# A change to a kernel

A Trainium2 kernel in raw Bass. Each change is traced through the code before it is run; then its result is given, and at the end why.

## The inputs

From the reference program:

~~~python
kernel_name = 'mk_macaron_d1_jaxref_r8_8a7b65'
~~~

The reference program's inputs, by name, type and shape:

~~~text
L0_attn_x: float32 [8, 512, 128]
L0_attn_miu_x: float32 [1, 1, 128]
L0_attn_lambda_: float32 [5, 1, 1, 128]
L0_attn_A_lora: float32 [128, 160]
L0_attn_B_lora: float32 [5, 32, 128]
L0_attn_td_miu: float32 [1, 1, 128]
L0_attn_td_A: float32 [128, 64]
L0_attn_td_B: float32 [64, 128]
L0_attn_u: float32 [2, 64]
L0_attn_Wr: float32 [128, 128]
L0_attn_Wk: float32 [128, 128]
L0_attn_Wv: float32 [128, 128]
L0_attn_Wg: float32 [128, 128]
L0_attn_Wo: float32 [128, 128]
L0_attn_gn_gamma: float32 [128]
L0_attn_gn_beta: float32 [128]
L0_ffn_ln1_w: float32 [128]
L0_ffn_ln1_b: float32 [128]
L0_ffn_w_qkv: float32 [128, 384]
L0_ffn_w_proj: float32 [128, 128]
L0_ffn_ln2_w: float32 [128]
L0_ffn_ln2_b: float32 [128]
L0_ffn_gate_w: float32 [128, 8]
L0_ffn_gate_b: float32 [8]
L0_ffn_w1: float32 [8, 128, 512]
L0_ffn_w2: float32 [8, 512, 128]
~~~

## The kernel

This version passes the check below. Parts that the changes do not touch are left out, as marked.

~~~python
from contextlib import ExitStack
import concourse.bass as bass
from concourse import mybir
F32 = mybir.dt.float32
BF16 = mybir.dt.bfloat16
I32 = mybir.dt.int32
ALU = mybir.AluOpType
ACT = mybir.ActivationFunctionType
AX_X = mybir.AxisListType.X
ds = bass.ds
P = 128
B, T = 8, 512
TOK = B * T
NT = TOK // P
TPB = T // P
# ... lines 16 to 21 stand in the diff
HALF = 64
MAXROW = HALF - SPLITS
STACK = HALF
VW = 32
E, HID = 8, 512
HC = HID // P
SLOTS = TOK // P + E
EPS = 1e-5
RING = 4
SL = 8
ST = NT // SL
SW = ST * P
LATE = 24
def own(nc, name):
    return f"{name}_{nc.next_id()}"
class Phase(ExitStack):
    def __init__(self, nc):
        super().__init__()
        self.nc, self.semaphores = nc, []
    def semaphore(self, name):
        self.semaphores.append(self.nc.alloc_semaphore(own(self.nc, name)))
        return self.semaphores[-1]
    def __exit__(self, *failure):
        if failure[0] is None:
            self.nc.clear_and_free_semaphores(self.semaphores)
# ... lines 47 to 49 left out
    for sem, value in waits:
        eng.wait_ge(sem, value)
    eng.sem_inc(passed, 1)
def pipeline(eng, count, stages, step, unroll=2):
    peeled = -(-(stages + stages % 2 + 2) // unroll) * unroll
    for j in range(peeled):
        step(j, j % unroll, lambda k, j=j: j >= k)
    with eng.Fori(peeled // unroll, count // unroll) as turn:
        for i in range(unroll):
            step(unroll * turn + i, i, lambda k: True)
    for j in range(count, count + stages):
        step(j, j % unroll, lambda k, j=j: j - k < count)
def after(eng, sem, j, back=0, per=1):
    if not isinstance(j, int) or j - back >= 0:
        eng.wait_ge(sem, (j - back + 1) * per)
def after_same_parity(eng, sem, j, i, back=0, per=16):
    if not isinstance(j, int) or j - back >= 0:
        eng.wait_ge(sem, (j - back - i) * (per // 2) + per)
class LayerNorm:
    def __init__(self, nc, ctx, name, tiles, eps, width=P, bufs=1):
        self.nc, self.tiles, self.eps, self.width, self.bufs = nc, tiles, eps, width, bufs
        def sb(what, shape, dt=F32):
            return ctx.enter_context(nc.sbuf_tensor(own(nc, f"{name}_{what}"), shape, dt))
        self.total, self.mean = sb("total", [P, tiles]), sb("mean", [P, tiles])
        self.square_sum, self.power = sb("square_sum", [P, tiles]), sb("power", [P, tiles])
        self.square = sb("square", [P, tiles, width])
        self.var, self.rstd = sb("var", [P, bufs, tiles]), sb("rstd", [P, bufs, tiles])
        self.centered = [sb(f"centered{i}", [P, tiles, width]) for i in range(bufs)]
        def sem(what):
            return ctx.semaphore(f"{name}_{what}")
        self.passed = sem("passed")
        self.mean_step, self.sum_step, self.pool_step = sem("mean_step"), sem("sum_step"), sem("pool_step")
        self.is_centered, self.is_squared = sem("is_centered"), sem("is_squared")
        self.var_ready, self.done = sem("var_ready"), sem("done")
# ... lines 84 to 128 left out
def load_constants(nc, ctx, d, x_all, padding, xs):
    s = {}
    def sb(name, shape, dt=F32):
        s[name] = ctx.enter_context(nc.sbuf_tensor(own(nc, name), shape, dt))
        return s[name]
    def column(name):
        return d["L0_ffn_" + name].rearrange("(c a) -> c a", a=1)
    first = [(sb("ident", [P, P]), d["ident"]), (sb("w_qkv", [P, 3 * P]), d["w_qkv"]),
# ... lines 137 to 161 left out
    loaded, rest_loaded = ctx.semaphore("constants_loaded"), ctx.semaphore("rest_loaded")
    s["padding"] = padding
    s["x_loaded"] = [ctx.semaphore("x_loaded0"), ctx.semaphore("x_loaded1")]
    cast = ctx.semaphore("ident_cast")
    zeros_set, zeroed = ctx.semaphore("zeros_set"), ctx.semaphore("zeroed")
    x_slices = slices_of(d["L0_attn_x"])
    def load_rest(sp):
        with sp.Fori(1, SL // 2) as pair:
            for i in range(2):
                sp.wait_ge(s["x_loaded"][i], 16 * pair)
                here = ds((2 * pair + i) * ST, ST)
                sp.dma_start(x_all[:, here, :], x_slices[:, here, :]).then_inc(s["x_loaded"][i], 16)
    def load_late(sp, part):
# ... lines 175 to 182 left out
        elif part <= E + 4:
            f = part - E - 1
            at = slice(f * LORA, (f + 1) * LORA)
            sp.dma_start(s["B_lora"][at, f, :], d[a + "B_lora"][f]).then_inc(rest_loaded, 16)
# ... lines 187 to 189 left out
    with nc.Block() as block:
        @block.sync
        def _(sp):
            for dst, src in first:
                sp.dma_start(dst[:], src).then_inc(loaded, 16)
            for i in range(2):
                here = slice(i * ST, (i + 1) * ST)
                sp.dma_start(x_all[:, here, :], x_slices[:, here, :]).then_inc(s["x_loaded"][i], 16)
            sp.wait_ge(loaded, 16 * len(first))
            sp.wait_ge(zeros_set, 3)
        @block.vector
        def _(vec):
            vec.wait_ge(loaded, 16 * len(first))
            nc.vector.memset(s["ones"][:], 1.0).then_inc(cast, 1)
            vec.wait_ge(cast, 1)
        @block.gpsimd
        def _(pool):
            nc.gpsimd.memset(s["B_lora"][:], 0.0).then_inc(zeros_set, 1)
# ... lines 208 to 214 stand in the diff
        sems = []
        def sem(name):
            x = ctx.semaphore(name)
            sems.append(x)
            return x
        def sbs(name, shape, dt=F32):
            return [sb(f"{name}{i}", shape, dt) for i in range(2)]
        def sem(name):
            return ctx.semaphore(name)
        stats, moments = sb("stats", [P, ST, 6]), sbs("moments", [P, ST, 2])
        spread, scales, power = sbs("spread", [P, 2, ST]), sbs("scales", [P, 2, ST]), sb("power", [P, 2, ST])
        stats_made, moments_made, spread_made, scales_made, normed = (
            sem("stats_made"), sem("moments_made"), sem("spread_made"), sem("scales_made"), sem("normed"))
        power_set = sem("power_set")
        zn, hT = sbs("zn", [P, ST, P]), sbs("hT", [P, SW])
        parts = {k: sbs(k + "_parts", [P, SPLITS, SW], F32R) for k in "qk"}
        ones_set, turned, h_ready = sem("ones_set"), sem("turned"), sem("h_ready")
        made = {k: sem(k + "_made") for k in "qkv"}
# ... lines 233 to 238 stand in the diff
            def _(sp):
                def step(j, i, present):
                    o = 1 - i
                    if present(3):
                        for k, dram in (("q", qd), ("k", kd)):
# ... lines 244 to 249 stand in the diff
                for k in "qk":
                    for i in range(2):
                        sp.wait_ge(stored[k][i], 16 * SL // 2)
            @block.vector
            def _(vec):
                v = nc.vector
                def moments_of(j, i):
                    after(vec, moments_made, j, 1)
                    for q in range(ST):
                        v.bn_stats(stats[:, q, :], x_all[:, j * ST + q, :] if isinstance(j, int)
                                   else x_all[:, ds(j * ST + q, 1), :].rearrange("p a c -> p (a c)")).then_inc(stats_made, 1)
# ... lines 261 to 266 left out
                    after(vec, scales_made, j, 2)
# ... lines 268 to 270 left out
                def norm(j, i):
                    vec.wait_ge(scales_made, j + 1)
                    after(vec, turned, j, 2)
                    for q in range(ST):
                        x = x_all[:, ds(j * ST + q, 1), :].rearrange("p a c -> p (a c)")
                        z = z_all[:, ds(j * ST + q, 1), :].rearrange("p a c -> p (a c)")
# ... lines 277 to 281 left out
                def step(j, i, present):
                    o = 1 - i
                    if present(0):
                        if load is not None:
                            after_same_parity(vec, s["x_loaded"][i], j, i)
                        moments_of(j, i)
                    if present(1):
                        norm(j - 1, o)
                    if present(3):
                        for k in "qk":
                            after(vec, high[k], j, 3)
                            v.tensor_tensor(parts[k][o][:, 1, :], psX[k][o], parts[k][o][:, 0, :].bitcast(F32),
                                            ALU.subtract).then_inc(low[k], 1)
                pipeline(vec, SL, 3, step)
            @block.scalar
            def _(act):
                a = nc.scalar
                def step(j, i, present):
                    o = 1 - i
                    if present(3):
                        for k in "qk":
                            after(act, made[k], j, 3)
                            after_same_parity(act, stored[k][o], j - 3, o, 2)
                            a.activation(parts[k][o][:, 0, :], psX[k][o], ACT.Copy).then_inc(high[k], 1)
                    if present(2):
                        after(act, turned, j, 2)
                        after(act, made["v"], j, 4)
                        a.activation(hT[i][:], psT[i], ACT.Identity, bias=s["ln1_b"][:, 0:1],
                                     scale=s["ln1_w"][:, 0:1]).then_inc(h_ready, 1)
                    if present(3):
                        after(act, made["v"], j, 3)
                        if isinstance(j, int) and j == 3:
                            act.wait_ge(ones_set, 1)
                        a.activation(v_all[:, ds((j - 3) * ST, ST), :, 0:DK],
                                     psV[o].rearrange("p (t h d) -> p t h d", h=H, d=DK), ACT.Copy).then_inc(v_kept, 1)
                pipeline(act, SL, 3, step)
            @block.gpsimd
            def _(pool):
                g = nc.gpsimd
                def step(j, i, present):
                    if present(0):
# ... lines 323 to 328 stand in the diff
                pipeline(pool, SL, 0, step)
            @block.tensor
            def _(pe):
                t = nc.tensor
                def step(j, i, present):
                    o = 1 - i
                    if present(3):
                        after(pe, h_ready, j, 3)
                        for m, k in enumerate("qk"):
                            after(pe, low[k], j, 5)
                            t.matmul(psX[k][o], s["w_qkv"][:, m * P:(m + 1) * P], hT[o][:],
                                     start=True, stop=True).then_inc(made[k], 1)
                        after(pe, v_kept, j, 5)
                        for q in range(ST):
                            last = t.matmul(psV[o][:, q * P:(q + 1) * P], hT[o][:, q * P:(q + 1) * P],
                                            s["w_qkv"][:, 2 * P:], start=True, stop=True)
                        last.then_inc(made["v"], 1)
                    if present(2):
                        after(pe, normed, j, 2)
                        for q in range(ST):
# ... lines 349 to 364 stand in the diff
        neg_wide = sb("neg_wide", [P, P], F32R)
        neg_parts = neg_wide[:, 0:NMAX].rearrange("p (e a m) -> p e a m", e=2, a=SPLITS)
        max_rows = [sb(f"max_rows{i}", [P, P], F32R) for i in range(2)]
# ... lines 368 to 375 stand in the diff
        e_ready, e_read = sem("e_ready"), sem("e_read")
        pv_unit = sem("pv_unit")
        split_step, split_done, rows_turned, rows_kept, rows_placed = (
            sem("split_step"), sem("split_done"), sem("rows_turned"), sem("rows_kept"), sem("rows_placed"))
# ... lines 380 to 382 left out
        RINGS, FIRST_RING = 3, 4
# ... lines 384 to 387 left out
        RING = []
# ... lines 389 to 396 left out
        def ring(*user):
            return ps[:, FIRST_RING + RING.index(user) % RINGS, :]
        def half(h):
            return slice(HALF * (h % 2), HALF * (h % 2) + STACK)
        def score_rows(h):
            return slice(HALF * (h % 2), HALF * (h % 2) + MAXROW)
# ... lines 403 to 406 left out
                for g in range(NG):
                    step(b, g, False, False)
            for g in range(NG):
                step(B - 1, g, False, True)
# ... lines 411 to 428 stand in the diff
                        at, rows = HALF * e + MAXROW, SPLITS * PAIRS * TPB
                        sp.dma_start(qs[g][at:at + SPLITS, :, :].bitcast(F32),
                                     max_rows[i][e * rows:(e + 1) * rows, :].bitcast(F32)).then_inc(rows_placed, 16)
                def step(b, g, first, last):
                    G = NG * b + g
                    if not (last and g == NG - 1):
# ... lines 435 to 443 stand in the diff
                else:
                    for b in range(B):
                        for g in range(NG):
                            step(b, g, b == 0, b == B - 1)
                            if 0 < b < B - 1:
                                load[1](sp, NG * (b - 1) + g)
                    load[2](sp)
# ... lines 451 to 465 stand in the diff
                    g_.tensor_copy(vs[g][:, :, :, 0:DK + 1],
                                   v_all[:, ds(b * TPB, TPB), g * GROUP:(g + 1) * GROUP, :]).then_inc(v_staged, 1)
                def split_max(i, group):
                    m = maxima[i][:].rearrange("p e h q -> p e (h q)")
                    turned = [] if isinstance(group, int) and group == 0 else [(rows_turned, group)]
                    wait_apart(pool, pool_passed, (s_read, 8 * group + 8), *turned)
                    g_.tensor_copy(neg_parts[:, :, 0, :], m).then_inc(split_step, 1)
                    wait_apart(pool, pool_passed, (split_step, group + 1))
                    g_.tensor_tensor(neg_parts[:, :, 1, :], m, neg_parts[:, :, 0, :].bitcast(F32),
                                     ALU.subtract).then_inc(split_done, 1)
                def normalize(b, g, count):
                    pool.wait_ge(o_copied, count)
                    g_.tensor_tensor(inv[:], o_rows[:, :, :, DK], minus_one[:], ALU.pow).then_inc(inv_ready, 1)
                    wait_apart(pool, pool_passed, (inv_ready, count))
# ... lines 480 to 486 stand in the diff
                split_max(1, 1)
                def step(b, g, first, last):
                    if not first or g > 0:
                        bb, gg = (b, g - 1) if g else (b - 1, NG - 1)
                        if not last or g == 0:
                            pool.wait_ge(pv_unit, TPB * (NG * b + g))
                            stage(bb + 1, gg)
                        normalize(bb, gg, NG * b + g)
                    if not (last and g >= NG - 2):
                        split_max(g % 2, NG * b + g + 2)
# ... lines 497 to 499 left out
            def _(pe):
                t = nc.tensor
                def score(g, u, h, count):
                    if h % 2 == 0 and not (isinstance(count, int) and count < 2):
                        pe.wait_ge(s_read, count - 1)
                    mm = t.matmul(psS[:, h, :], qs[g][score_rows(h), h // 2, u * P:(u + 1) * P],
                                  ks[g][score_rows(h), h // 2, :], start=True, stop=True)
                    if h % 2:
                        mm.then_inc(s_ready, 1)
                def ring_free(b, g, first, last, *user):
                    G = NG * b + g
                    at = RING.index(user) - RINGS
                    if at < 0 and first and g == 0:
                        return
                    if at >= 0 and RING[at] == ("o",) and first and g == 0:
                        at -= RINGS
                    if at >= 0 and RING[at] == ("m",) and last and g == NG - 1:
                        at -= RINGS
                    group = G if at >= 0 else G - 1
                    before = RING[at]
                    if before[0] == "e":
                        pe.wait_ge(e_read, GROUP * TPB * group + GROUP * before[1] + before[2] + 1)
# ... lines 522 to 525 left out
                def exponent(b, g, first, last, u, n):
                    h = E_ORDER[n]
                    ring_free(b, g, first, last, "e", u, n)
                    t.matmul(ring("e", u, n), ks[g][half(h), h // 2, u * P:(u + 1) * P], qs[g][half(h), h // 2, :],
                             start=True, stop=True).then_inc(e_ready, 1)
                def pv(g, u, unit, part):
                    if part == 0:
                        pe.wait_ge(e_read, 4 * unit + 4)
                    here = slice(part * T // 2, (part + 1) * T // 2)
                    for h in range(GROUP):
                        last = t.matmul(psO[VW * h:VW * (h + 1), here], vs[g][:, u, h, :], probs[u % 2][:, h, here],
# ... lines 537 to 539 left out
                def turn_max(count):
                    pe.wait_ge(split_done, count)
                    t.transpose(ring("m")[:, 0:P], neg_wide[:].bitcast(F32), s["ident"][:]).then_inc(rows_turned, 1)
                def turn_o(count):
                    pe.wait_ge(o_kept, count)
# ... lines 545 to 561 stand in the diff
                    g2, b2 = (g + 2) % NG, (b if g < 2 else b + 1)
                    for u in range(TPB):
                        if u == 0:
                            pe.wait_ge(rows_placed, PLACED * (G + 1))
                            if ahead:
                                pe.wait_ge(loaded[g2], PER_LOAD * (b2 + 1))
# ... lines 568 to 571 left out
                        def values(part):
                            if u > 0:
                                if u == 1 and part == 0:
                                    pe.wait_ge(v_staged, G + 1)
                                    if not (first and g == 0):
                                        pe.wait_ge(o_kept, G)
                                pv(g, u - 1, unit - 1, part)
                            elif not (first and g == 0):
                                pv((g - 1) % NG, TPB - 1, unit - 1, part)
                        ahead_score(0)
                        exponent(b, g, first, last, u, 0)
                        ahead_score(1)
                        exponent(b, g, first, last, u, 1)
# ... lines 585 to 587 left out
                        exponent(b, g, first, last, u, 2)
# ... lines 589 to 604 left out
            def _(act):
                a = nc.scalar
                def keep_rows(i, count):
                    act.wait_ge(rows_turned, count)
                    if not (isinstance(count, int) and count < 3):
                        act.wait_ge(rows_placed, PLACED * (count - 2))
                    a.activation(max_rows[i][0:NMAX, :], ring("m")[0:NMAX, 0:P], ACT.Copy).then_inc(rows_kept, 1)
                def keep_o(count):
                    act.wait_ge(pv_unit, TPB * count)
                    if not (isinstance(count, int) and count < 2):
                        act.wait_ge(o_turned, count - 1)
                    a.activation(oT[:], psO, ACT.Copy).then_inc(o_kept, 1)
                def copy_o(count):
                    act.wait_ge(o_turned, count)
                    if not (isinstance(count, int) and count == 1):
                        act.wait_ge(o_done, count - 1)
                    a.activation(o_rows[:], ring("o").rearrange("p (q h w) -> p q h w", q=TPB, h=GROUP)[:, :, :, 0:DK + 1],
                                 ACT.Copy).then_inc(o_copied, 1)
                keep_rows(0, 1)
                def step(b, g, first, last):
                    G = NG * b + g
                    for u in range(TPB):
                        unit = TPB * G + u
                        if u == 1 and not (first and g == 0):
                            keep_o(G)
                        if u == 1 and not (last and g == NG - 1):
                            keep_rows((g + 1) % 2, G + 2)
                        if u == 2 and not (first and g == 0):
                            copy_o(G)
                        for n, h in enumerate(E_ORDER):
                            act.wait_ge(e_ready, 4 * unit + n + 1)
                            if n == 0 and not (first and g == 0 and u < 2):
                                act.wait_ge(pv_unit, unit - 1)
                            a.activation(probs[u % 2][:, h, :], ring("e", u, n), ACT.Exp,
                                         scale=float(DK) ** -0.5).then_inc(e_read, 1)
                bodies(act, step)
                keep_o(NG * B)
                copy_o(NG * B)
# ... lines 643 to 651 stand in the diff
                        vec.wait_ge(split_done, group - 1)
                    v.tensor_reduce(maxima[i][:, :, pair, u:u + 1], psS[:, 2 * pair:2 * pair + 2, :], AX_X,
                                    ALU.max, negate=True).then_inc(s_read, 1)
                for i in range(2):
                    for u in range(TPB):
                        for pair in range(PAIRS):
                            reduce_pair(i, u, pair, i)
                def step(b, g, first, last):
                    G = NG * b + g
                    ahead = not (last and g >= NG - 2)
                    for u in range(TPB):
                        if ahead:
                            for pair in range(PAIRS):
                                reduce_pair(g % 2, u, pair, G + 2)
                bodies(vec, step)
class Count:
    def __init__(self, sem):
        self.sem, self.n = sem, 0
# ... lines 670 to 673 left out
def project_phase(nc, ps, s, x_all, z_all, rows, expert, first_row, xs):
    with Phase(nc) as ctx:
        def sb(name, shape, dt=F32):
            return ctx.enter_context(nc.sbuf_tensor(own(nc, name), shape, dt))
        def sem(name):
            return ctx.semaphore(name)
        def sbs(name, shape, dt=F32):
# ... lines 681 to 686 left out
        index, base = sb("index", [P, E]), sb("base", [P, E])
# ... lines 688 to 706 left out
        with nc.Block() as block:
            @block.sync
            def _(sp):
                sp.wait_ge(pads_ready, 1)
                for e in range(E):
                    row = sp.value_load(pad_row[0:1, e:e + 1], min_val=0, max_val=E * (TOK + P) - P)
                    sp.dma_start(xs[ds(row, P), :], s["padding"][:, 0, :]).then_inc(padded, 16)
# ... lines 714 to 766 left out
            def _(act):
                a = nc.scalar
                a.activation(rows[:, :, P:], s["token"][:].unsqueeze(2), ACT.Copy).then_inc(numbered, 1)
# ... lines 770 to 783 left out
            def _(vec):
# ... lines 785 to 844 left out
                def first(done):
# ... lines 846 to 852 left out
                def places(j):
# ... lines 854 to 859 left out
                    added = steps.mark(v.tensor_tensor(place[:], r[:, 0:ST * E].rearrange("p (t e) -> p t e", e=E),
# ... lines 861 to 906 left out
                vec.wait_ge(ranks_read, SL)
                v.tensor_copy(pad_row[:], counted[:]).then_inc(pads_ready, 1)
                done = steps.mark(v.tensor_tensor(total[:], counted[:], base[:], ALU.subtract))
                vec.wait_ge(vector_step, done)
                done = steps.mark(v.tensor_tensor(above[:], total[:].unsqueeze(2).broadcast_to([P, E, NT]),
# ... lines 912 to 918 left out
                done = steps.mark(v.tensor_tensor(over[:], c[:, 0:SLOTS].unsqueeze(2).broadcast_to([P, SLOTS, E]),
# ... lines 920 to 924 left out
                done = steps.mark(v.tensor_tensor(over[:], over[:], delta[:].unsqueeze(1).broadcast_to([P, SLOTS, E]), ALU.mult))
# ... lines 926 to 928 left out
                done = steps.mark(v.scalar_tensor_tensor(first_row[:], c[:, 0:SLOTS], float(P), row_f[:], ALU.mult, ALU.add))
                vec.wait_ge(vector_step, done)
            @block.gpsimd
            def _(pool):
                g = nc.gpsimd
                def scatter(j):
                    pool.wait_ge(normed, j + 1)
                    pool.wait_ge(placed, j + 1)
                    for i in range(j * ST, (j + 1) * ST):
                        pool.indirect_dma_start(xs, bass.IndirectOffsetOnAxis(ap=slot[:, i:i + 1], axis=0),
                                                rows[:, i, :], None).then_inc(scattered, 16)
# ... lines 940 to 953 left out
def expert_phase(nc, ps, s, expert, first_row, xs, ys):
    with Phase(nc) as ctx:
        def sb(name, shape, dt=F32):
            return [ctx.enter_context(nc.sbuf_tensor(own(nc, f"{name}{i}"), shape, dt)) for i in range(2)]
        def sem(name):
            return ctx.semaphore(name)
# ... lines 960 to 969 left out
        with nc.Block() as block:
            @block.sync
            def _(sp):
                def load(j, i):
                    row = sp.value_load(first_row[0:1, ds(j, 1)], min_val=0, max_val=E * (TOK + P) + (SLOTS - NT - 1) * P)
                    sp.dma_start(xt[i][:], xs[ds(row, P), :]).then_inc(x_loaded[i], 16)
# ... lines 976 to 1013 left out
                def step(j, i, present):
                    i %= 2
                    o = 1 - i
                    if present(0):
                        after(act, x_turned, j, 0)
                        after(act, first_done, j, 2)
                        a.activation(xT[i][:], psX[i][:, 0:P], ACT.Identity, bias=s["ln2_b"][:, 0:1],
                                     scale=s["ln2_w"][:, 0:1]).then_inc(xT_kept, 1)
                    if present(1):
                        after(act, first_done, j, 1)
                        after(act, second_done, j, 3)
                        a.activation(hidT[o][:].rearrange("p c t -> p (c t)"), psH[o], ACT.Gelu_apprx_tanh).then_inc(hidT_kept, 1)
                pipeline(act, SLOTS, 2, step, unroll=RING)
            @block.vector
            def _(vec):
                v = nc.vector
                def step(j, slot, present):
                    out_slot = (slot - 2) % RING
                    i = slot % 2
                    if present(0):
                        first_expert = vec.value_load(expert[0:1, ds(j, 1)], min_val=0, max_val=E - 1)
                        after(vec, first_done, j, 2)
                        v.tensor_copy(w1_now[i][:].unsqueeze(1), s["w1"][:, ds(first_expert, 1), :]).then_inc(w1_staged, 1)
                    if present(2):
                        after(vec, second_done, j, 2)
                        if not isinstance(j, int) or j >= 2 + RING:
                            vec.wait_ge(y_stored[out_slot], (16 // RING) * (j - 2 - out_slot))
                        v.tensor_copy(yt[out_slot][:], psY[i][:, 0:P]).then_inc(y_kept, 1)
                pipeline(vec, SLOTS, 2, step, unroll=RING)
            @block.gpsimd
            def _(pool):
                def step(j, slot, present):
                    if present(1):
                        tile, at = j - 1, (slot - 1) % RING
                        waits = [(x_loaded[at], (16 // RING) * (tile - at) + 16)]
                        if not isinstance(j, int) or tile >= RING:
                            waits.append((y_stored[at], (16 // RING) * (tile - at)))
                        wait_apart(pool, passed, *waits)
                        nc.gpsimd.tensor_copy(number[at][:], xt[at][:, P:]).then_inc(numbered, 1)
                    if present(2):
                        out_slot = (slot - 2) % RING
                        wait_apart(pool, passed, (y_kept, j - 1), (numbered, j - 1))
                        pool.indirect_dma_start(ys, bass.IndirectOffsetOnAxis(ap=number[out_slot][:], axis=0), yt[out_slot][:], None,
                                                bounds_check=TOK - 1, oob_is_err=False).then_inc(y_stored[out_slot], 16)
# ... lines 1058 to 1060 left out
def combine_phase(nc, x_all, y_all, ys, out):
    with Phase(nc) as ctx:
        y_loaded = [ctx.semaphore(f"y_loaded{j}") for j in range(SL)]
        added, stored = ctx.semaphore("added"), ctx.semaphore("stored")
        slices = [slice(j * ST, (j + 1) * ST) for j in range(SL)]
        with nc.Block() as block:
            @block.sync
            def _(sp):
                for j, here in enumerate(slices):
                    sp.dma_start(y_all[:, here, :], tiles_of(ys)[:, here, :]).then_inc(y_loaded[j], 16)
# ... lines 1071 to 1077 left out
            def _(act):
                for j, here in enumerate(slices):
                    act.wait_ge(added, j + 1)
                    act.dma_start(slices_of(out)[:, here, :], x_all[:, here, :]).then_inc(stored, 16)
                act.wait_ge(stored, 16 * SL)
def load_outputs(sp, y_all, ys, y_loaded):
    def step(j, i, present):
        here = ds(j * ST, ST)
        after_same_parity(sp, y_loaded[i], j, i, 2)
        sp.dma_start(y_all[:, here, :], tiles_of(ys)[:, here, :]).then_inc(y_loaded[i], 16)
    pipeline(sp, SL, 0, step)
class Signal:
    def __init__(self, nc, ctx, name, per=1):
        self.sem, self.per = ctx.semaphore(name), per
    def wait(self, eng, b, k=None):
        eng.wait_ge(self.sem, self.per * b + (self.per if k is None else k) + 1)
    def at(self, b, k=None):
# ... lines 1095 to 1099 left out
LORA = 32
NH, HS = 2, 64
BLOCK = 32
# ... lines 1103 to 1105 left out
def turn_phase(nc, ps, s, x_all, y_all, ys, zT):
    with Phase(nc) as ctx:
        ln = LayerNorm(nc, ctx, "lnr", ST, EPS, bufs=2)
        normed = [ctx.enter_context(nc.sbuf_tensor(own(nc, f"r_normed{i}"), [P, ST, P], F32)) for i in range(2)]
        y_loaded = [ctx.semaphore(f"y_loaded{i}") for i in range(2)]
        added, turned, kept, zero = (ctx.semaphore(n) for n in ("added", "r_turned", "r_kept", "r_zero"))
        with nc.Block() as block:
# ... lines 1113 to 1117 left out
                def step(j, i, present):
                    o = 1 - i
                    if present(0):
                        x = x_all[:, ds(j * ST, ST), :]
                        after_same_parity(vec, y_loaded[i], j, i)
                        nc.vector.scalar_tensor_tensor(x, y_all[:, ds(j * ST, ST), :], 0.5, x, ALU.mult,
                                                       ALU.add).then_inc(added, 1)
                        wait_apart(vec, ln.passed, (added, j + 1))
                        ln.center(vec, j, x, i)
                    if present(1):
                        after(vec, turned, j, 3)
                        ln.scale_on_vector(vec, j - 1, normed[o][:], o)
                    if present(0):
                        ln.variance(vec, j, i)
                pipeline(vec, SL, 1, step)
            @block.scalar
            def _(act):
                def step(j, i, present):
                    o = 1 - i
                    if present(0):
                        ln.squares(act, j, i)
                    if present(1):
                        after(act, turned, j, 1)
                        nc.scalar.activation(zT[:, ds(j - 1, 1), 1:], ps[:, o:o + 1, :], ACT.Copy).then_inc(kept, 1)
# ... lines 1142 to 1146 left out
                def step(j, i, present):
                    ln.power_(pool, j, i)
# ... lines 1149 to 1151 left out
                def step(j, i, present):
                    if present(0):
                        ln.wait_done(pe, j)
                        after(pe, kept, j, 2)
                        for q in range(ST):
                            last = nc.tensor.transpose(ps[:, i, q * P:(q + 1) * P], normed[i][:, q, :], s["ident"][:])
                        last.then_inc(turned, 1)
                pipeline(pe, SL, 0, step)
def recurrence_phase(nc, ps, s, x_all, zT):
    with Phase(nc) as ctx:
        def sb(name, shape, dt=F32):
            return ctx.enter_context(nc.sbuf_tensor(own(nc, "r_" + name), shape, dt))
        def two(name, shape, dt=F32):
# ... lines 1165 to 1170 left out
        passed = {e: ctx.semaphore("r_passed_" + e) for e in ("vec", "pool", "pe")}
# ... lines 1172 to 1219 left out
        started, halved = ctx.semaphore("r_started"), ctx.semaphore("r_halved")
# ... lines 1221 to 1238 left out
        with nc.Block() as block:
            @block.vector
            def _(vec):
# ... lines 1242 to 1310 left out
                def scan_state(b, i):
                    kv_made.wait(vec, b)
                    for c in range(1, TPB):
                        for h in range(NH):
                            at = slice(h * HS, (h + 1) * HS)
                            kv = ps[at, KV_BANK, (c - 1) * P + h * HS:(c - 1) * P + (h + 1) * HS]
                            n = 2 * (c - 1) + h
                            if c == 1:
                                v.tensor_copy(state[0][at, at], kv).then_inc(state_step.sem, 1)
# ... lines 1320 to 1342 left out
                def keep_level(b, l):
                    wait_apart(vec, passed["vec"], level_made.at(b, l + 1), level_kept.at(b, l), near_kept.at(b, 0))
# ... lines 1345 to 1353 left out
            def _(pool):
                g = nc.gpsimd
                users = (td_made, k_made, v_made, r_made, g_made)
                def mix_mixed(f):
                    def part(b, i):
                        x = zT[:, ds(b, 1), 1:].rearrange("p a t -> p (a t)")
                        wait_apart(pool, passed["pool"], shift_ready.at(b, f + 1), users[f].at(b, 0))
# ... lines 1361 to 1389 left out
            def _(act):
# ... lines 1391 to 1439 left out
                def scan_keys(b, i):
# ... lines 1441 to 1447 left out
                    for at, to in ((slice(0, 32), slice(32, 64)), (slice(64, 96), slice(96, 128)), (slice(0, 64), slice(64, 128))):
                        a.activation(aT[at, :, :, to], far[at, :, :, to], ACT.Copy).then_inc(far_kept.sem, 1)
                    level_kept.wait(act, b)
                    for q in range(P // BLOCK):
                        at = slice(q * BLOCK, (q + 1) * BLOCK)
                        a.activation(aT[at, :, :, at], diag[at, :, :, :], ACT.Copy).then_inc(near_kept.sem, 1)
# ... lines 1454 to 1458 left out
            def _(pe):
                t = nc.tensor
                def project(b, bank, weights, f, made, rows=P):
                    mixed_ready.wait(pe, b, f + 1)
                    t.matmul(ps[0:rows, bank, :], weights, mixed[f][:], start=True, stop=True).then_inc(made.sem, 1)
# ... lines 1464 to 1508 left out
                def level(b, i, l):
# ... lines 1510 to 1519 left out
                    for c in range(TPB):
                        for block_ in range(P // BLOCK):
                            for h in range(NH):
                                at = slice(h * HS, (h + 1) * HS)
# ... lines 1524 to 1531 left out
                def scan_far(b, i):
                    bank = LEVEL_BANK
                    for half in (BLOCK, 2 * BLOCK):
                        l = 5 if half == BLOCK else 6
                        wait_apart(pe, passed["pe"], q_next.at(b, l), k_next.at(b, l), level_kept.at(b))
                        q, k = qx[l % 2], kx[l % 2]
                        for c in range(TPB):
                            for first in range(0, P, 2 * half):
                                for h in range(NH):
                                    at = slice(h * HS, (h + 1) * HS)
# ... lines 1542 to 1598 left out
def program(nc, d, out):
    with Phase(nc) as ctx:
        def sb(name, shape, dt=F32):
            return ctx.enter_context(nc.sbuf_tensor(own(nc, name), shape, dt))
        ps = ctx.enter_context(nc.psum_tensor("ps", [P, 8, 512], F32))
        x_all, z_all = sb("x_all", [P, NT, P]), sb("z_all", [P, NT, P])
        rows = sb("rows", [P, NT, P + 1])
        y_all = rows[:, :, 0:P]
        qd = nc.dram_tensor("q_split", (SPLITS * DK, H, TOK), F32, kind="Internal").ap()
        kd = nc.dram_tensor("k_split", (SPLITS * DK, H, TOK), F32, kind="Internal").ap()
        xs = nc.dram_tensor("sorted", (E * (TOK + P) + (SLOTS - NT) * P, P + 1), F32, kind="Internal").ap()
        ys = nc.dram_tensor("expert_out", (TOK, P), F32, kind="Internal").ap()
        padding = sb("padding", [P, SLOTS - NT, P + 1])
        s, *load = load_constants(nc, ctx, d, x_all, padding, xs)
        expert, first_row = sb("expert", [P, SLOTS], I32), sb("first_row", [P, SLOTS], I32)
# ... lines 1614 to 1621 stand in the diff
        with ExitStack() as inner:
            zT = inner.enter_context(nc.sbuf_tensor("zT", [P, B, T + 1], F32))
            turn_phase(nc, ps, s, x_all, y_all, ys, zT)
            recurrence_phase(nc, ps, s, x_all, zT)
        ffn()
        combine_phase(nc, x_all, y_all, ys, out)
# ... lines 1628 to 1630 left out
def kernel(**inputs):
# ... lines 1632 to 1637 left out
    def give(name, a):
        a = _np.ascontiguousarray(a)
        arrays[f"in_{name}"] = a
        d[name] = nc.dram_tensor(f"in_{name}", a.shape, _mybir.dt.from_np(a.dtype), kind="ExternalInput").ap()
# ... lines 1642 to 1644 left out
    for i in range(0, 2 * P, P):
        w[:, i:i + P] = w[:, i:i + P].reshape(P, H, DK).transpose(0, 2, 1).reshape(P, P)
# ... lines 1647 to 1665 left out
~~~

## The check

Each version is built for the chip and then run in the instruction-level simulator with its race detector on. The run must end, and the outputs must be finite and agree with the reference within bounds. A version can fail by a data race, a semaphore race, a deadlock, NaN or inf, wrong values, a read of memory that it has not written, or a refusal by the build. The simulator fills memory that was never written with NaN and refuses most reads of bytes that still belong to an earlier tile. The race detector takes semaphore waits and drains, with what follows from them, as order. Queue order serves between TensorE's matmuls and transposes, except in the row-tile case below; on another engine it does not order a compute instruction's write after an earlier compute instruction's read, whatever the distance. It also counts as data races, when nothing orders them, two engines on one PSUM bank and 32-partition quadrant, reads included; two matmuls from different row tiles of one tiling mode into one bank and quadrant; and two Pool instructions in which different Q7 cores both read or both write the same 16 partitions, the cores being counted from each operand's start partition. A wait on an engine's compute instruction covers its earlier compute instructions. Most reads of SBUF or PSUM bytes last written under another tensor's name are refused, padding included.

## Change 1, to the kernel above

~~~diff
--- before.py
+++ after.py
@@ -16,6 +16,7 @@
 H, DK = 16, 8
 GROUP = 4
 NG = H // GROUP
+PAIRS = GROUP // 2
 F32R = mybir.dt.float32r
 SPLITS = 2
 ROWS = SPLITS * SPLITS * DK
@@ -208,7 +209,34 @@
             nc.gpsimd.memset(padding[:, :, 0:P], 0.0).then_inc(zeros_set, 1)
             nc.gpsimd.memset(padding[:, :, P:], float(TOK)).then_inc(zeros_set, 1)
     return s, load_rest, load_late, wait_rest
-def qkv_phase(nc, ps, s, x_all, z_all, v_all, qd, kd, load=None):
+class Stacks:
+    def __init__(self, nc, ctx, semaphores, qd, kd):
+        def sb(name, shape, dt=F32):
+            return ctx.enter_context(nc.sbuf_tensor(own(nc, name), shape, dt))
+        self.q = [sb(f"q_stack{i}", [P, PAIRS, T], F32R) for i in range(NG)]
+        self.k = [sb(f"k_stack{i}", [P, PAIRS, T], F32R) for i in range(NG)]
+        self.v = [sb(f"v_stack{i}", [P, TPB, GROUP, VW]) for i in range(NG)]
+        self.loaded = [semaphores(own(nc, f"stack_loaded{i}")) for i in range(NG)]
+        self.constants_set = semaphores(own(nc, "constants_set"))
+        self.qd, self.kd = qd, kd
+    def load_group(self, sp, b, g):
+        def rows(dram, first, count, e):
+            heads = dram.rearrange("c (n p e) t -> c n p e t", p=PAIRS, e=2)
+            return heads[first:first + count, g, :, e, ds(b * T, T)]
+        for e in range(2):
+            for a in range(SPLITS):
+                row = HALF * e + a * SPLITS * DK
+                sp.dma_start(self.q[g][row:row + SPLITS * DK, :, :].bitcast(F32),
+                             rows(self.qd, 0, SPLITS * DK, e)).then_inc(self.loaded[g], 16)
+                for at in (row, row + DK):
+                    sp.dma_start(self.k[g][at:at + DK, :, :].bitcast(F32),
+                                 rows(self.kd, a * DK, DK, e)).then_inc(self.loaded[g], 16)
+    def set_constants(self, g_, i):
+        for e in range(2):
+            g_.memset(self.q[i][HALF * e + ROWS:HALF * e + MAXROW, :, :].bitcast(F32), 0.0).then_inc(self.constants_set, 1)
+            g_.memset(self.k[i][HALF * e + ROWS:HALF * e + STACK, :, :].bitcast(F32), 1.0).then_inc(self.constants_set, 1)
+        g_.memset(self.v[i][:], 0.0).then_inc(self.constants_set, 1)
+def qkv_phase(nc, ps, s, x_all, z_all, v_all, qd, kd, stacks, load=None):
     with Phase(nc) as ctx:
         def sb(name, shape, dt=F32):
             return ctx.enter_context(nc.sbuf_tensor(own(nc, name), shape, dt))
@@ -233,6 +261,7 @@
         high, low = ({k: sem(k + w) for k in "qk"} for w in ("_high", "_low"))
         v_kept, stored = sem("v_kept"), {k: [sem(k + "_stored0"), sem(k + "_stored1")] for k in "qk"}
         psT, psV = [ps[:, i, :] for i in range(2)], [ps[:, 6 + i, :] for i in range(2)]
+        FIRST_LOADS = (4, 5, 8, 9)
         psX = {"q": [ps[:, 2 + i, :] for i in range(2)], "k": [ps[:, 4 + i, :] for i in range(2)]}
         with nc.Block() as block:
             @block.sync
@@ -244,6 +273,10 @@
                             after(sp, low[k], j, 3)
                             sp.dma_start(dram.rearrange("(c i) h t -> (i h) c t", i=DK)[:, :, ds((j - 3) * SW, SW)],
                                          parts[k][o][:].bitcast(F32)).then_inc(stored[k][o], 16)
+                    if isinstance(j, int) and j in FIRST_LOADS:
+                        for k in "qk":
+                            sp.wait_ge(stored[k][0], 16)
+                        stacks.load_group(sp, 0, FIRST_LOADS.index(j))
                 if load is not None:
                     load[0](sp)
                 pipeline(sp, SL, 3, step)
@@ -323,6 +356,8 @@
                         pool.wait_ge(spread_made, j + 1)
                         after(pool, normed, j, 2)
                         g.tensor_tensor(scales[i][:], spread[i][:], power[:], ALU.pow).then_inc(scales_made, 1)
+                    if isinstance(j, int) and 2 <= j < 2 + NG:
+                        stacks.set_constants(g, j - 2)
                 g.memset(power[:], -0.5).then_inc(power_set, 1)
                 pool.wait_ge(power_set, 1)
                 g.memset(v_all[:, :, :, DK:], 1.0).then_inc(ones_set, 1)
@@ -349,16 +384,13 @@
                             last = t.transpose(psT[i][:, q * P:(q + 1) * P], zn[i][:, q, :], s["ident"][:])
                         last.then_inc(turned, 1)
                 pipeline(pe, SL, 3, step)
-def attention_phase(nc, ps, s, v_all, y_all, qd, kd, load=None):
+def attention_phase(nc, ps, s, v_all, y_all, stacks, load=None):
     with Phase(nc) as ctx:
         def sb(name, shape, dt=F32):
             return ctx.enter_context(nc.sbuf_tensor(own(nc, name), shape, dt))
         def sem(name):
             return ctx.semaphore(name)
-        PAIRS = GROUP // 2
-        qs = [sb(f"q_stack{i}", [P, PAIRS, T], F32R) for i in range(NG)]
-        ks = [sb(f"k_stack{i}", [P, PAIRS, T], F32R) for i in range(NG)]
-        vs = [sb(f"v_stack{i}", [P, TPB, GROUP, VW]) for i in range(NG)]
+        qs, ks, vs, loaded = stacks.q, stacks.k, stacks.v, stacks.loaded
         probs = [sb(f"probs{i}", [P, GROUP, T]) for i in range(2)]
         maxima = [sb(f"maxima{i}", [P, 2, PAIRS, TPB]) for i in range(2)]
         NMAX = 2 * SPLITS * PAIRS * TPB
@@ -368,8 +400,7 @@
         oT = sb("oT", [P, T])
         o_rows, inv = sb("o_rows", [P, TPB, GROUP, DK + 1]), sb("inv", [P, TPB, GROUP])
         minus_one = sb("minus_one", [P, TPB, GROUP])
-        k_set, q_set, v_set = sem("k_set"), sem("q_set"), sem("v_set")
-        loaded = [sem(f"stack_loaded{i}") for i in range(NG)]
+        v_set = sem("v_set")
         pool_passed, pe_passed = sem("pool_passed"), sem("pe_passed")
         v_staged = sem("v_staged")
         s_ready, s_read = sem("s_ready"), sem("s_read")
@@ -411,18 +442,6 @@
         with nc.Block() as block:
             @block.sync
             def _(sp):
-                def load_group(b, g):
-                    def rows(dram, first, count, e):
-                        heads = dram.rearrange("c (n p e) t -> c n p e t", p=PAIRS, e=2)
-                        return heads[first:first + count, g, :, e, ds(b * T, T)]
-                    for e in range(2):
-                        for a in range(SPLITS):
-                            row = HALF * e + a * SPLITS * DK
-                            sp.dma_start(qs[g][row:row + SPLITS * DK, :, :].bitcast(F32),
-                                         rows(qd, 0, SPLITS * DK, e)).then_inc(loaded[g], 16)
-                            for at in (row, row + DK):
-                                sp.dma_start(ks[g][at:at + DK, :, :].bitcast(F32),
-                                             rows(kd, a * DK, DK, e)).then_inc(loaded[g], 16)
                 def place(g, i, count):
                     sp.wait_ge(rows_kept, count)
                     for e in range(2):
@@ -435,9 +454,7 @@
                         place((g + 1) % NG, (g + 1) % 2, G + 2)
                     if not last:
                         sp.wait_ge(e_ready, GROUP * TPB * (G + 1))
-                        load_group(b + 1, g)
-                for g in range(NG):
-                    load_group(0, g)
+                        stacks.load_group(sp, b + 1, g)
                 place(0, 0, 1)
                 if load is None:
                     bodies(sp, step)
@@ -451,15 +468,7 @@
             @block.gpsimd
             def _(pool):
                 g_ = nc.gpsimd
-                for i in range(NG):
-                    for e in range(2):
-                        g_.memset(qs[i][HALF * e + ROWS:HALF * e + MAXROW, :, :].bitcast(F32), 0.0).then_inc(q_set, 1)
-                for i in range(2, NG):
-                    for e in range(2):
-                        g_.memset(ks[i][HALF * e + ROWS:HALF * e + STACK, :, :].bitcast(F32), 1.0).then_inc(q_set, 1)
-                pool.wait_ge(q_set, 3 * NG)
-                for i in range(NG):
-                    g_.memset(vs[i][:], 0.0).then_inc(v_set, 1)
+                pool.wait_ge(stacks.constants_set, 5 * NG)
                 g_.memset(neg_wide[:, NMAX:].bitcast(F32), 0.0).then_inc(v_set, 1)
                 g_.memset(minus_one[:], -1.0).then_inc(v_set, 1)
                 def stage(b, g):
@@ -480,7 +489,7 @@
                     g_.tensor_tensor(y_all[:, ds(b * TPB, TPB), g * GROUP * DK:(g + 1) * GROUP * DK].rearrange(
                         "p q (h d) -> p q h d", h=GROUP), o_rows[:, :, :, 0:DK],
                         inv[:].unsqueeze(3).broadcast_to([P, TPB, GROUP, DK]), ALU.mult).then_inc(o_done, 1)
-                pool.wait_ge(v_set, NG + 2)
+                pool.wait_ge(v_set, 2)
                 for g in range(NG):
                     stage(0, g)
                 split_max(0, 0)
@@ -545,17 +554,15 @@
                     for q in range(TPB):
                         last = t.transpose(ring("o")[:, q * P:(q + 1) * P], oT[:, q * P:(q + 1) * P], s["ident"][:])
                     last.then_inc(o_turned, 1)
+                pe.wait_ge(stacks.constants_set, 5 * NG)
                 for i in range(2):
-                    pe.wait_ge(k_set, 2 * (i + 1))
-                    pe.wait_ge(q_set, 2 * (i + 1))
                     pe.wait_ge(loaded[i], PER_LOAD)
                     for u in range(TPB):
                         for h in range(GROUP):
                             score(i, u, h, 8 * i + 2 * u + h // 2)
                     if i == 0:
-                        pe.wait_ge(v_set, NG + 2)
+                        pe.wait_ge(v_set, 2)
                         turn_max(1)
-                pe.wait_ge(q_set, 3 * NG)
                 def step(b, g, first, last):
                     G = NG * b + g
                     ahead = not (last and g >= NG - 2)
@@ -643,9 +650,6 @@
             @block.vector
             def _(vec):
                 v = nc.vector
-                for i in range(2):
-                    for e in range(2):
-                        v.memset(ks[i][HALF * e + ROWS:HALF * e + STACK, :, :].bitcast(F32), 1.0).then_inc(k_set, 1)
                 def reduce_pair(i, u, pair, group):
                     vec.wait_ge(s_ready, 8 * group + 2 * u + pair + 1)
                     if u == 0 and pair == 0 and not (isinstance(group, int) and group < 2):
@@ -1614,8 +1618,9 @@
         def ffn(load=None):
             with ExitStack() as inner:
                 v_all = inner.enter_context(nc.sbuf_tensor(own(nc, "v_all"), [P, NT, H, DK + 1], F32))
-                qkv_phase(nc, ps, s, x_all, z_all, v_all, qd, kd, load)
-                attention_phase(nc, ps, s, v_all, y_all, qd, kd, load)
+                stacks = Stacks(nc, inner, ctx.semaphore, qd, kd)
+                qkv_phase(nc, ps, s, x_all, z_all, v_all, qd, kd, stacks, load)
+                attention_phase(nc, ps, s, v_all, y_all, stacks, load)
             project_phase(nc, ps, s, x_all, z_all, rows, expert, first_row, xs)
             expert_phase(nc, ps, s, expert, first_row, xs, ys)
         ffn(load)
~~~

### Trace

1. The hunks in order.
- Constants: `PAIRS = GROUP // 2` = 2 becomes global.
- `Stacks`: owns the `q`, `k` and `v` stacks, `loaded[0..3]` and `constants_set`, with `load_group` and `set_constants`.
- `qkv_phase` signature gains `stacks`.
- `FIRST_LOADS = (4, 5, 8, 9)`.
- sync step of `qkv_phase`: waits on `stored[k][0]`, then group loads.
- Pool step of `qkv_phase`: `stacks.set_constants(g, j - 2)` under an integer condition.
- `attention_phase`: takes the stacks; `k_set` and `q_set` go, `v_set` stays.
- sync of `attention_phase`: local `load_group` and the first four loads go.
- Pool of `attention_phase`: memsets go, a wait `constants_set` >= `5 * NG` comes, and `v_set` is awaited at 2.
- PE of `attention_phase`: the same new wait; `k_set` and `q_set` waits go.
- Vector of `attention_phase`: K memsets go.
- `ffn`: builds `Stacks` between `v_all` and the two phases.

2. Sizes and names. NT = 32, SL = 8, ST = 4, SW = 512, NG = 4. One q or k stack is 2 * 512 * 4 = 4096 B per partition, and one v stack is 4 * 4 * 32 * 4 = 2048 B, so the stacks take 40 KiB. They were already live in the attention phase beside 16 KiB of `probs` and roughly 5 KiB more. In the qkv phase they now stand beside `zn` 4 KiB, `hT` 4 KiB and `parts` 16 KiB. The peak rises by only a few KiB over the attention phase's. Other constants are left out, so the exact total cannot be formed; the growth is small.

3. Are the early loads on sync placed where `j` is an integer? `pipeline(sp, SL, 3, step)` gives peeled = -(-(3 + 1 + 2) // 2) * 2 = 6. The peeled integers are j = 0..5. `Fori(3, 4)` covers j = 6, 7, and the tail is j = 8, 9, 10. All of 4, 5, 8, 9 are integers, so groups 0, 1, 2, 3 are each loaded once.

4. Does a group load read `qd` and `kd` before they are stored? The slice 0 store is issued at j = 3 with i = 1, o = 0, incrementing `stored[k][0]` by 16. At j = 4 the store of slice 1 goes to `stored[k][1]`, so only slice 0 can have raised `stored[k][0]`, and `sp.wait_ge(stored[k][0], 16)` means its full count. Slice 0 is 512 tokens, exactly batch 0's T. The Trainium skill's DMA page says that once the full increment of 16 has arrived the data has landed. At j = 5 slice 2's store is queued on `stored[k][0]` before the wait, but the same engine already observed 16 at j = 4. The read is ordered.

5. Rows of the loads. For e = 0: q rows 0..15 and 16..31; k rows 0..7, 8..15, 16..23, 24..31. e = 1 adds 64. That is 2 * 2 * 3 = 12 DMAs of 16 per group. The memsets use `HALF * e + ROWS` = 32 and 96: q 32..61, k 32..63, then 96.. for e = 1. These are disjoint from the loads, so no write meets a write. Start partitions 32 and 96 are the ones the removed memsets used, and a Pool memset of SBUF needs no PSUM port.

6. Count of `constants_set`. One call of `set_constants` makes 2 * 2 memsets on q and k plus 1 on v, so 5. Four calls would give 20 = `5 * NG`. The constant agrees, provided all four calls are issued.

7. Are they issued? The condition is `isinstance(j, int) and 2 <= j < 2 + NG`, so integers 2, 3, 4, 5 are needed. The Pool's pipeline is `pipeline(pool, SL, 0, step)`, with stages = 0, unlike sync's 3.
- peeled = -(-(0 + 0 + 2) // 2) * 2 = 2, so `step` gets integers j = 0 and 1. Both fail `2 <= j`.
- `eng.Fori(1, 4)` runs turn = 1, 2, 3 and passes `2 * turn + i`, standing for j = 2..7. The passing code treats such a `j` as a non-integer: `after` and `moments_of` branch on `isinstance(j, int)` and the views use `ds(j * ST + q, 1)`. The condition is False at build time, and the loop body is emitted once without any call.
- The tail is `range(8, 8)`, empty.
So no call to `set_constants` is emitted on any trip.

8. Could another line raise `constants_set`? The diff has increments of it only inside `set_constants`, and its only call is the one in this Pool step. The semaphore comes from `ctx.semaphore` of the outer phase and stays at 0. The q padding rows 32..61, k rows 32..63 and the whole of `v` also stay unwritten.

9. What follows in `attention_phase`? Pool's first instruction is `pool.wait_ge(stacks.constants_set, 5 * NG)`, a wait for 20 with value 0. PE has the same wait before its first `score`. With PE stopped, `s_ready` stays 0 and Vector stops at the first `reduce_pair`. `rows_turned` stays 0, so Activation stops in `keep_rows(0, 1)`; `rows_kept` stays 0, so sync stops in `place(0, 0, 1)`. All five engines wait for ever.

10. Could another failure come first? The unwritten stack rows would be read only by matmuls behind PE's wait, so no unwritten-memory read occurs. The removed `k_set` and `q_set` waits have no remaining user. The four early group loads are ordered as in step 4 and use semaphores of the outer phase, so the qkv phase's clear does not touch them; no printed line races there. Within the qkv phase nothing waits on `constants_set`, so that phase completes.

11. Weighing. Space, store-to-load order and load counts hold up. The missing Pool calls are certain on every schedule and are met at the start of the first attention phase. The forecast is a hang on `constants_set`, whether the build or the simulator names it.

Verdict before the run: it deadlocks (chance of passing: 3 in 100).

### Result

The version deadlocked.

~~~text
DeadlockException: Deadlock detected!
simulate(): machine quiescent with 33 timeline(s) still parked — deadlock:
  core 0 I-1419: parked on SemWait { wait: SyncWait { sync_type: semaphore, id: 111, ant_name: Some("constants_set_153_154"), wait_mode: sem_ge_imm, wait_value: Some(20), wait_reg: None }, receive_overhead_ns: 35 }
  core 0 I-1693: parked on SemWait { wait: SyncWait { sync_type: semaphore, id: 111, ant_name: Some("constants_set_153_154"), wait_mode: sem_ge_imm, wait_value: Some(20), wait_reg: None }, receive_overhead_ns: 12 }
  core 0 I-3284: parked on SemWait { wait: SyncWait { sync_type: semaphore, id: 123, ant_name: Some("rows_turned_897"), wait_mode: sem_ge_imm, wait_value: Some(1), wait_reg: None }, receive_overhead_ns: 8 }
[cut]
~~~

## Trying a fix

Step 7 found it: I-1419 and I-1693 wait for 20 on `constants_set_153_154`, which nothing increments; I-3284's `rows_turned_897` wait for 1 follows from it, and the message is cut. A repair must issue all 20 memsets, separating Pool starts 32/96 from 0; after Pool's pipeline, both fit.

~~~diff
--- before.py
+++ after.py
@@ -232,9 +232,12 @@
                     sp.dma_start(self.k[g][at:at + DK, :, :].bitcast(F32),
                                  rows(self.kd, a * DK, DK, e)).then_inc(self.loaded[g], 16)
-    def set_constants(self, g_, i):
-        for e in range(2):
-            g_.memset(self.q[i][HALF * e + ROWS:HALF * e + MAXROW, :, :].bitcast(F32), 0.0).then_inc(self.constants_set, 1)
-            g_.memset(self.k[i][HALF * e + ROWS:HALF * e + STACK, :, :].bitcast(F32), 1.0).then_inc(self.constants_set, 1)
-        g_.memset(self.v[i][:], 0.0).then_inc(self.constants_set, 1)
+    def set_constants(self, pool, g_):
+        for i in range(NG):
+            for e in range(2):
+                g_.memset(self.q[i][HALF * e + ROWS:HALF * e + MAXROW, :, :].bitcast(F32), 0.0).then_inc(self.constants_set, 1)
+                g_.memset(self.k[i][HALF * e + ROWS:HALF * e + STACK, :, :].bitcast(F32), 1.0).then_inc(self.constants_set, 1)
+        pool.wait_ge(self.constants_set, 4 * NG)
+        for i in range(NG):
+            g_.memset(self.v[i][:], 0.0).then_inc(self.constants_set, 1)
 def qkv_phase(nc, ps, s, x_all, z_all, v_all, qd, kd, stacks, load=None):
     with Phase(nc) as ctx:
@@ -357,10 +360,10 @@
                         after(pool, normed, j, 2)
                         g.tensor_tensor(scales[i][:], spread[i][:], power[:], ALU.pow).then_inc(scales_made, 1)
-                    if isinstance(j, int) and 2 <= j < 2 + NG:
-                        stacks.set_constants(g, j - 2)
                 g.memset(power[:], -0.5).then_inc(power_set, 1)
                 pool.wait_ge(power_set, 1)
                 g.memset(v_all[:, :, :, DK:], 1.0).then_inc(ones_set, 1)
                 pipeline(pool, SL, 0, step)
+                pool.wait_ge(scales_made, SL)
+                stacks.set_constants(pool, g)
             @block.tensor
             def _(pe):
~~~

Sixteen q and k memsets plus four v memsets reach 20. The waits for `scales_made` at 8 and `constants_set` at 16 keep Pool writes starting at partitions 32 and 96 apart from those starting at 0, a race that merely enabling the calls would expose. No buffers are added. The early group loads, never yet consumed in a run, are the remaining risk; their counts and store order hold, so passing is likely. Chance of passing: 87 in 100.

The patched version passed the check.

The patched version passed, though it was not run on a chip. The patch cures the fault: all 20 increments are emitted and the padding and `v` stacks are written. It gives up the spread of the memsets over slices 2 to 5; they still fall within `qkv_phase`, after the last `scales_made`. The calls could also stand before the pipeline, but the wait for `scales_made` at 8 could not: there it would never be met, and a wait for `ones_set` could take its place. That placement was not run. Neither ordering wait was tested alone, so the run does not prove the race that the forecast names.

## Why change 1 failed

The code decides it: in this Pool step a Python `isinstance(j, int)` test holds only on trips that `pipeline` unrolls, and the body of Pool's `Fori(1, 4)` is emitted once, with the test false. Before the change, the memsets stood in plain Python loops over the groups, on Pool and for two K stacks on Vector, so each was emitted, and `pool.wait_ge(q_set, 3 * NG)` kept the Pool memsets starting at 32 and 96 apart from the `v` memsets at 0. A chip would hang too, since no instruction raises the semaphore; the Trainium skill's page on debugging hangs lists unsatisfiable semaphore waits as a cause.

The trace in hindsight. The forecast was right, and by the real cause. Step 7 decided it; the counts of step 6 and the chain of step 9 hold. Step 2 left the exact space total open because constants are left out; the simulator was reached, so the build did not refuse the version. Step 10 looked for another failure but did not examine the order of the added Pool memsets against their neighbours. As none was emitted, the first result settles nothing about them, and the patched version passed with waits around them, so no run shows what happens without those waits. That pass also bears out the early group loads of steps 3 to 5.

To carry over. When work is hung on an integer test of the loop index inside a helper that peels some trips, compute the peel count for that engine's own `stages` argument: sync's 3 unrolled trips 0 to 5 and 8 to 10 outside the `Fori`, Pool's 0 only 0 and 1.
